# A change to a kernel

A Trainium2 kernel in raw Bass. Each change is traced through the code before it is run; then its result is given, and at the end why.

## The inputs

From the reference program:

~~~python
kernel_name = 'mk_gnn_ffn_d2_gnn_r16_70a71f'
~~~

The reference program's inputs, by name, type and shape:

~~~text
x: float32 [6250, 256]
src: int32 [100000]
dst: int32 [100000]
edge_attr_64: float32 [100000, 64]
L0_gnn_u: float32 [64, 128]
L0_gnn_W1: float32 [448, 512]
L0_gnn_b1: float32 [512]
L0_gnn_W2: float32 [512, 256]
L0_gnn_b2: float32 [256]
L0_ffn_Wr: float32 [256, 8]
L0_ffn_br: float32 [8]
L0_ffn_W1: float32 [8, 256, 512]
L0_ffn_b1: float32 [8, 512]
L0_ffn_W2: float32 [8, 512, 256]
L0_ffn_b2: float32 [8, 256]
L0_ffn_gamma: float32 [256]
L0_ffn_beta: float32 [256]
L1_gnn_W: float32 [256, 256]
L1_ffn_gate_w: float32 [256, 8]
L1_ffn_gate_b: float32 [8]
L1_ffn_w1: float32 [8, 256, 1024]
L1_ffn_b1: float32 [8, 1024]
L1_ffn_w2: float32 [8, 1024, 256]
L1_ffn_b2: float32 [8, 256]
~~~

## The kernel

This version passes the check below. Parts that the changes do not touch are left out, as marked.

~~~python
import concourse.bass as bass
from concourse import mybir
from contextlib import ExitStack
NODES, EDGES, D, DE, DG = 6250, 100000, 256, 64, 128
P = 125
T, ET = NODES // P, EDGES // P
GT = 2
G, N = T // GT, GT * P
EB = 10
B = ET // EB
K = 5
HID0, HID1, HID2 = 512, 512, 1024
E, CAP = 8, 977
SLOTS = 1000
ST = SLOTS // P
# ... lines 16 to 21 left out
TB = -(-NODES // BR)
# ... lines 23 to 28 left out
ND = 5
# ... lines 30 to 47 left out
NB = NODES + 128
# ... lines 49 to 66 left out
XW = D + 3
EPS = 1e-5
FMAX = 3.4028234663852886e38
class Steps:
    def __init__(self, sem=None):
        self.sem, self.base, self.k = sem, 0, 0
    def up(self):
        self.k += 1
        return 1
    def value(self):
        return self.base + self.k
def in_turns(eng, steps, body, total, head, tail, unit, first=0):
    per = 0
    for g in range(first, first + head):
        had = steps.value()
        body(g)
        per = steps.value() - had
    start = steps.value()
    with eng.Fori((first + head) // unit, (total - tail) // unit) as i:
        for s in range(unit):
            g = i * unit + s
            steps.base, steps.k = start + (g - first - head) * per, 0
            body(g, s)
            assert steps.k == per
    steps.base, steps.k = start + (total - tail - first - head) * per, 0
# ... lines 92 to 100 left out
def build(nc, a, out):
    f32, f32r, bf16, i32, u32 = mybir.dt.float32, mybir.dt.float32r, mybir.dt.bfloat16, mybir.dt.int32, mybir.dt.uint32
    ALU, ACT, AX = mybir.AluOpType, mybir.ActivationFunctionType, mybir.AxisListType.X
    ctx = ExitStack()
    with ctx:
        def sb(name, shape, dt=f32):
            return ctx.enter_context(nc.sbuf_tensor(name, shape, dt))
        def sem(name):
            return ctx.enter_context(nc.semaphore(name))
        place = {}
        def area(name, shape):
            place[name] = -(-nc.sbuf_base // 32) * 32
            return sb(name, shape)
        def dram(name, rows, cols):
            return nc.dram_tensor(name, (rows, cols), f32, kind="Internal").ap()
        sorted_rows = [dram(f"sorted{c}", CG[c] * GA * BR, RW) for c in range(len(CB))]
        node_sum = [dram(f"node_sum{k}", NODES + P, D) for k in range(K)]
        hid_x = nc.dram_tensor("hid_x", (G, 128, 4 * N), f32, kind="Internal").ap()
        h_rows = dram("h_rows", NODES, D)
        h_parts = dram("h_parts", TB * BR, 2 * D)
        ends_kept = dram("ends_kept", P, 3 * ET)
        tab_kept = dram("tab_kept", BR, 2 * ND * TB + ND)
        sorted_ends = nc.dram_tensor("sorted_ends", (BR, 2, KS), f32, kind="Internal").ap()
        x3_rows = dram("x3_rows", NODES, XW)
        x_area = area("x", [128, T * D])
        x = x_area[0:P, :].rearrange("p (t d) -> p t d", t=T)
        big = area("big", [128, T * D])
        mid = area("mid", [128, 10240])
        hT = area("hT", [128, 2, 8, N])
        xg_area = area("xg", [P, 2 * GT * D])
        xg = xg_area[:, :].rearrange("p (s t d) -> p s t d", s=2, t=GT)
# ... lines 132 to 138 stand in the diff
        KEPT = 3 * ET
# ... lines 140 to 147 stand in the diff
        ones = ones_all[0:P, :]
        iota_f = sb("lo_iota", [128, 2 * P])
        lo_iota = iota_f[0:P, :]
        hi_iota = sb("hi_iota", [P, T])
        e_iota = sb("e_iota", [P, E])
        n_iota = sb("n_iota", [P, T])
        spare = sb("spare", [P, 1])
        not_first = sb("not_first", [P, P])
        dup = sb("dup", [P, 2, EB])
        windows = sb("windows", [1, 2 * B])
        met = sb("met", [P, 1])
        in_order = sb("in_order", [1, 1], i32)
        away = sb("away", [P, 2, EB])
        iota_i = sb("iota_i", [128, 2 * P], i32)
        neg_half = sb("neg_half", [P, T])
        stat = sb("stat", [P, 2, GT, 6])
        mv = sb("mv", [P, 2, GT, 2])
        var = sb("var", [P, 2, GT])
        rstd = sb("rstd", [P, 2, GT])
        stat2 = sb("stat2", [P, 2, GT, 6])
        mv2 = sb("mv2", [P, 2, GT, 2])
        var2 = sb("var2", [P, 2, GT])
        rstd2 = sb("rstd2", [P, 2, GT])
        stat5 = sb("stat5", [P, 5, 6])
        mv5 = sb("mv5", [P, 5, 2])
        mv1 = sb("mv1", [P, T, 2])
        rstd1 = sb("rstd1", [P, T])
        cnt = sb("cnt", [P, T])
# ... lines 176 to 186 left out
        rt_id = sb("rt_id", [1, E], u32)
# ... lines 188 to 202 left out
        rowb, o = cut(big, P, 0, 2 * EB * P)
        S, o = cut(big, P, o, 2 * EB * P)
        SL, o = cut(big, P, o, EB * P)
        SL = SL.rearrange("p (t q) -> p t q", t=EB)
        rowb = rowb.bitcast(i32).rearrange("p (s t q) -> p s t q", s=2, t=EB)
        S = S.rearrange("p (s t q) -> p s t q", s=2, t=EB)
        bk_count = big[0:P, 0:EB * max(CB) * TB]
        pos = big[0:P, 12000:12000 + ET]
        bk_hot = mid[0:P, 0:EB * max(CB) * TB // 2].bitcast(bf16)
        src_i = xTg[0:P, :, :, :].rearrange("p a c n -> p (a c n)")[:, 0:ET].bitcast(i32)
        src_hi = big[0:P, 11000:11000 + EB * max(CB)]
# ... lines 214 to 222 left out
        quo_i = quo_i.bitcast(i32)
        place_words, o = cut(ends, 1, o, WP * NGA)
        place_words = place_words.bitcast(i32)
        step_off, o = cut(ends, TB, o, 2)
        dst_i = big[0:P, 9800:9800 + DB * EB].bitcast(i32)
        dst_p = big[0:P, 10200:10200 + DB * EB]
        btab = big[:, 11200:11200 + 2 * ND * TB + ND]
        first_words = big[0:1, 11700:11700 + ND * TB].bitcast(i32)
        assert o <= 2 * 8 * N
        va = [area_.rearrange("p (t d) -> p t d", t=EB) for area_ in (
            yb[:, :, :, :].rearrange("p s t d -> p (s t d)")[:, 0:EB * RW], wk_area[0:P, 0:EB * RW],
            xh[:, :, :, :].rearrange("p s t d -> p (s t d)")[:, 0:EB * RW], mid[0:P, 9386:9386 + EB * RW])]
        to_row = [idx_a[:, 0, :], idx_a[:, 1, :], idx_b[:, 0, :], idx_b[:, 1, :]]
        rows2, o = cut(big, BR, 0, NS * GA * RW)
        node_hot, _ = cut(big, BR, o, 2 * GA * BR)
        rows2 = rows2.rearrange("p (s t d) -> p s t d", s=NS, t=GA)
        node_hot = node_hot.rearrange("p (s t q) -> p s t q", s=2, t=GA)
        ohl, o = cut(big, P, o, CT * P)
        ohh, o = cut(big, P, o, CT * T)
# ... lines 242 to 245 left out
        hl_i = mid[0:P, 2 * ET:3 * ET].bitcast(i32)
        hl_w = mid[0:P, 3 * ET:4 * ET]
        raw_i = mid[0:100, 7200:9200].bitcast(i32).rearrange("t (k c p) -> t k c p", k=2, c=8)
# ... lines 249 to 263 left out
        xnT = big[:, 0:2 * NODES].rearrange("p (c n) -> p c n", c=2)
# ... lines 265 to 281 left out
        acc = big[0:P, 0:T * D].rearrange("p (t d) -> p t d", t=T)
        accT = big[:, 0:2 * NB].rearrange("p (c n) -> p c n", c=2)
# ... lines 284 to 300 left out
        at_words, o = cut(hT_flat, 1, o, NHB)
        at_words = at_words.bitcast(i32)
        range_words, o = cut(hT_flat, 1, o, len(RANGES) + 1)
        range_words = range_words.bitcast(i32)
        assert o <= 4000
        kept_lo = xTg[:, :, :, :].rearrange("p a c n -> p (a c n)")[:, 0:KS]
        idx4 = idx_a[:, :, :].rearrange("p s (j k) -> p (s j) k", j=2)
        tab_in = ends[:, 2800:2800 + 2 * ND * TB + ND]
        near = ps[:, 6, 0:500]
        tab = mid[0:P, 0:2 * K * GT * D].rearrange("p (s k t d) -> p s k t d", s=2, k=K, t=GT)
        row3 = xg_area[:, 16 * T:(16 + XW - D) * T].rearrange("p (t c) -> p t c", t=T)
        lo_hot, o = cut(big, P, 0, 2 * EB * P)
        hi_hot, o = cut(big, P, o, 2 * EB * E * ST)
        lo_hot = lo_hot.rearrange("p (s t q) -> p s t q", s=2, t=EB)
        hi_hot = hi_hot.rearrange("p (s t q) -> p s t q", s=2, t=EB)
        slot_token, slot_none, slot_from, slot_to = (wk_area[0:P, k * E * ST:(k + 1) * E * ST] for k in range(4))
        slot_from, slot_to = slot_from.bitcast(u32), slot_to.bitcast(u32)
        gate = big[0:P, 8240:8240 + 10 * T * E].rearrange("p (k q) -> p k q", k=10)
        gate3 = gate.rearrange("p k (t e) -> p k t e", t=T)
        g50 = xg[:, :, :, :].rearrange("p s t d -> p (s t d)")[:, 0:16 * T].rearrange("p (k t) -> p k t", k=16)
        prob = row3[:, :, PROB - D]
        acc_gate = wk_area[0:P, 0:2 * T * E].rearrange("p (t c e) -> p t c e", t=T, c=2)
        x_gate = yb[:, :, :, :].rearrange("p s t d -> p (s t d)")[:, 0:T * E]
        x_now = xh[:, 0, 0, :]
        xT1 = ends[:, KEPT:KEPT + 2 * P].rearrange("p (c n) -> p c n", c=2)
        id_gw = hT_flat[:, 3608:3608 + 2 * IW].rearrange("p (c n) -> p c n", c=2)
        tile_end, gate_sum = g50[:, 14, 0:E], g50[:, 15, 0:E]
        from_idx = idx_a[:, :, 0:ST]
# ... lines 329 to 335 stand in the diff
        xT_lo = over("xT_lo", "x", 4000, [128, 2, 2, N])
        h_whole = x_area[:, 5000:5000 + 8 * N].rearrange("p (m n) -> p m n", m=8)
        w1_hi = [over("w1_hi0", "x", 7000, [128, 2, HID2]), over("w1_hi1", "big", XE, [128, 2, HID2])]
        w2_hi = [over("w2_hi0", "x", 7000 + 2 * HID2, [128, 8, D]), over("w2_hi1", "big", XE + 2 * HID2, [128, 8, D])]
        w1_lo = over("w1_lo", "mid", 0, [128, 2, 2, HID2])
        w2_lo = over("w2_lo", "mid", 4096, [128, 2, 8, D])
        xT_hi = over("xT_hi", "xTg", 0, [128, 2, 2, N])
        nanw = mid[0:P, 8192:8192 + 4 * GT * D].rearrange("p (k t d) -> p k t d", k=4, t=GT)
        x_in = a["x"].rearrange("(t p) d -> p t d", p=P)
        out_v = out.rearrange("(t p) d -> p t d", p=P)
        attr = [a["edge_attr_64"][CFIRST[c] * EB * P:(CLAST[c] + 1) * EB * P, :].rearrange("(p i) d -> p i d", p=P) for c in range(len(CB))]
        src_in = [a["src"][CFIRST[c] * EB * P:(CLAST[c] + 1) * EB * P].rearrange("(p i) -> p i", p=P) for c in range(len(CB))]
        dst_in = [a["dst"][CFIRST[c] * EB * P:(CLAST[c] + 1) * EB * P].rearrange("(p i) -> p i", p=P) for c in range(ND)]
        sorted_v = [t.rearrange("(p t) d -> p t d", p=BR) for t in sorted_rows]
        sorted_z = [t.rearrange("(p t) d -> p (t d)", p=BR) for t in sorted_rows]
        h_v = h_rows.rearrange("(t p) d -> p t d", p=P)
        hp_v = h_parts[0:NODES, :].rearrange("(t p) d -> p t d", p=P)
        ns_v = [t[0:NODES, :].rearrange("(t p) d -> p t d", p=P) for t in node_sum]
        x3_v = x3_rows.rearrange("(t p) d -> p t d", p=P)
        s_dve, s_pool = sem("dve_steps"), sem("pool_steps")
        s_raw, s_x, s_wA, s_cst, s_wB, s_b2r = sem("raw_ends_in"), sem("x_in"), sem("wA_in"), sem("small_in"), sem("wB_in"), sem("b2rows_in")
        s_start, s_zreg = sem("zeros_then_floats_set"), [sem(f"region_zeroed{k}") for k in range(5)]
        s_src = [sem(f"src_in{k}") for k in range(2)]
        s_hist, s_histp, s_pos, s_words = sem("bucket_args"), sem("bucket_products"), sem("positions_set"), sem("place_words_set")
        s_col, s_put = sem("low_column_set"), [sem(f"edge_rows_put{k}") for k in range(NV)]
        s_csel, s_cmm = sem("count_onehots_set"), sem("counts_in_psum")
        s_srow, s_hot2, s_a2 = [sem(f"sorted_rows_in{i}") for i in range(NS)], sem("node_onehots_set"), sem("bucket_sums_in_psum")
        s_const = sem("constants_set")
# ... lines 364 to 393 left out
        s_xe, s_wE = [sem(f"slot_rows_in{i}") for i in range(2)], [sem(f"wE_in{i}") for i in range(2)]
# ... lines 395 to 412 left out
        QN = E * ST // GT
        QE = ST // GT
        HALF = (2, 3, 6, 7)
        HALF0 = (2, 3, 6, 1)
        def chunk_of(b):
            return max(c for c in range(len(CB)) if CFIRST[c] <= b)
        def of_expert(e, es, j):
            return (e, es, j) if j < QE else (e + 1, 1 - es, j - QE)
        def weight_piece(k, w1_, w2_):
            return w1_[:, k, :] if k < 2 else w2_[:, 4 * (k - 2):4 * (k - 1), :]
        block = ctx.enter_context(nc.Block())
        @block.sync
        def _(sp):
            steps = Steps()
            def load_ends(c):
                sp.dma_start(src_i[:, CFIRST[c] * EB:(CLAST[c] + 1) * EB], src_in[c]).then_inc(s_src[min(c, 1)], 16)
                if c < ND:
                    sp.dma_start(dst_i[:, CFIRST[c] * EB:(CLAST[c] + 1) * EB], dst_in[c]).then_inc(s_src[min(c, 1)], 16)
            def load_block(b):
                c, k = chunk_of(b), b % NV
                if b >= NV:
                    sp.wait_ge(s_put[k], 16 * EB * (b // NV))
                i = (b - CFIRST[c]) * EB
                sp.dma_start(va[k][:, :, 0:DE], attr[c][:, i:i + EB, :]).then_inc(s_va[k], 16)
            def zero_region(c, j):
                sp.dma_start(sorted_z[c][:, j * GA * RW:(j + 1) * GA * RW], z[:, 0:GA * RW]).then_inc(s_zreg[ZSEM[c]], 16)
            def load_hidden(g, s=None):
                s = g % 2 if s is None else s
                if not (isinstance(g, int) and g < 2):
                    sp.wait_ge(s_h1e, g * 2 - 2)
                sp.dma_start(hx[:, s], hid_x[bass.ds(g, 1)].rearrange("a p (m n) -> p (a m) n", m=4)).then_inc(s_hxin[s], 16)
            load_ends(0)
            load_block(0)
            for c in range(1, len(CB)):
                load_ends(c)
            sp.wait_ge(s_zreg[0], 16 * CG[0])
            for b in range(1, NV):
                load_block(b)
            for j in range(ZHALF):
                zero_region(1, j)
            sp.dma_start(raw_i[:, 0], a["src"].rearrange("(c t p) -> t c p", c=8, p=P)).then_inc(s_raw, 16)
            sp.dma_start(raw_i[:, 1], a["dst"].rearrange("(c t p) -> t c p", c=8, p=P)).then_inc(s_raw, 16)
            sp.dma_start(h_parts[NODES:TB * BR, :], z[0:TB * BR - NODES, 0:2 * D]).then_inc(s_kept, 16)
            regions = [(c, j) for c in range(2, len(CB)) for j in range(CG[c])]
            for b in range(NV, B):
                load_block(b)
                for _ in range(1 + b % 2):
                    if regions:
                        zero_region(*regions.pop(0))
                if b == WEIGHTS_AT:
                    sp.wait_ge(s_rawT, 1)
                    w1 = a["L0_gnn_W1"]
                    sp.dma_start(wA1x, w1[0:D, :].rearrange("(c p) f -> p c f", p=128)).then_inc(s_wA, 16)
                    sp.dma_start(wU, w1[D + DE:D + DE + DG, :]).then_inc(s_wA, 16)
                    sp.dma_start(wA1e, w1[D:D + DE, :]).then_inc(s_wA, 16)
                    sp.dma_start(wA2, a["L0_gnn_W2"].rearrange("(c p) d -> p c d", p=128)).then_inc(s_wA, 16)
            sp.wait_ge(s_hxw, 16 * G)
            load_hidden(0)
            load_hidden(1)
            sp.wait_ge(s_sched, 1)
            sp.dma_start(ends_kept, ends[0:P, 0:KEPT]).then_inc(s_kept, 16)
            sp.dma_start(tab_kept, btab).then_inc(s_kept, 16)
            sp.wait_ge(s_kset, ND * TB)
# ... lines 476 to 543 left out
                    sp.dma_start(x3_v[p, n, 0:D], x[p, n, :]).then_inc(s_rows[s], 16)
                    sp.dma_start(out_v[p, n, :], x[p, n, :]).then_inc(s_base, 16)
            def load_weights(e, s):
                sp.dma_start(w1E[:, s], a["L1_ffn_w1"][bass.ds(e, 1)].rearrange("a (c p) f -> p (a c) f", p=128)).then_inc(s_wE[s], 16)
                sp.dma_start(w2E[:, s], a["L1_ffn_w2"][bass.ds(e, 1)].rearrange("a (c p) d -> p (a c) d", p=128)).then_inc(s_wE[s], 16)
            def load_biases(e, s):
                with nc.allow_non_contiguous_dma(reason="a bias as a column"):
                    sp.dma_start(b1E[:, s], a["L1_ffn_b1"][bass.ds(e, 1)].rearrange("a (c p) -> p (a c)", p=128)).then_inc(s_wE[s], 16)
                sp.dma_start(b2E[:, s], a["L1_ffn_b2"][bass.ds(e, 1)].rearrange("a d -> (a d)").partition_broadcast(P)).then_inc(s_wE[s], 16)
            sp.wait_ge(s_upd, UPD + 1)
            for e in range(2):
                load_weights(e, e)
            in_turns(sp, steps, store_x3, G, 2, 3, 2)
            for e in range(2):
                load_biases(e, e)
            sp.wait_ge(s_gate, 2)
            with nc.allow_non_contiguous_dma(reason="three columns of the experts' rows"):
                for p in ROW_PARTS:
                    sp.dma_start(x3_v[p, :, D:XW], row3[p]).then_inc(s_prob, 16)
            def load_expert(e, s=None):
                s = e % 2 if s is None else s
                sp.wait_ge(s_y5, (e - 1) * QE)
                load_weights(e, s)
                load_biases(e, s)
            in_turns(sp, steps, load_expert, E, 0, 2, 2, first=2)
            for s in range(2):
                sp.wait_ge(s_sc[s], 16 * GT * QN // 2)
            sp.wait_ge(s_base, PW * G)
        @block.scalar
        def _(act):
            steps = Steps()
            act.wait_ge(s_start, 1)
            act.wait_ge(s_va[0], 16)
            for j in range(CG[0]):
                act.dma_start(sorted_z[0][:, j * GA * RW:(j + 1) * GA * RW], z[:, 0:GA * RW]).then_inc(s_zreg[ZSEM[0]], 16)
            def low_column(b):
                c, k, n = chunk_of(b), b % NV, slice(b * EB, (b + 1) * EB)
                if b == CFIRST[c]:
                    act.wait_ge(s_pos, c + 1)
                if b >= NV:
                    act.wait_ge(s_put[k], 16 * EB * (b // NV))
                act.activation(va[k][:, :, CW:CW + 1], src_lo[:, n].unsqueeze(2), ACT.Copy)
                if b < DB:
                    act.activation(va[k][:, :, CW + 1:RW], dst_p[:, n].unsqueeze(2), ACT.Copy)
                act.activation(to_row[k], pos[:, n], ACT.Copy).then_inc(s_col, 1)
            for b in range(NV):
                low_column(b)
            for j in range(ZHALF, CG[1]):
                act.dma_start(sorted_z[1][:, j * GA * RW:(j + 1) * GA * RW], z[:, 0:GA * RW]).then_inc(s_zreg[ZSEM[1]], 16)
            def row(name):
                return a[name].partition_broadcast(P)
            with nc.allow_non_contiguous_dma(reason="biases and u[0] as columns"):
                act.dma_start(b1A[:, :], a["L0_gnn_b1"].rearrange("(c p) -> p c", p=128)).then_inc(s_cst, 16)
                act.dma_start(u0[:, :], a["L0_gnn_u"][0:1, :].rearrange("a p -> p a")).then_inc(s_cst, 16)
            act.dma_start(b2A[:, :], row("L0_gnn_b2")).then_inc(s_cst, 16)
            act.dma_start(wr[:, :, :], a["L0_ffn_Wr"].rearrange("(c p) e -> p c e", p=128)).then_inc(s_cst, 16)
            act.dma_start(rt[:, 0, :], a["L0_ffn_br"].rearrange("(a e) -> a e", a=1)).then_inc(s_cst, 16)
            act.dma_start(gamma[:, :], row("L0_ffn_gamma")).then_inc(s_cst, 16)
            act.dma_start(beta[:, :], row("L0_ffn_beta")).then_inc(s_cst, 16)
            act.dma_start(wG[:, :, :], a["L1_gnn_W"].rearrange("(c p) e -> p c e", p=128)).then_inc(s_cst, 16)
            act.dma_start(gw[:, :, :], a["L1_ffn_gate_w"].rearrange("(c p) e -> p c e", p=128)).then_inc(s_cst, 16)
            act.dma_start(gb[:, :], row("L1_ffn_gate_b")).then_inc(s_cst, 16)
            for b in range(NV, XH_AT):
# ... lines 607 to 733 left out
            def ln1_again(g, s):
                if not (isinstance(g, int) and g < 2):
                    act.wait_ge(s_yr, YR + g - 1)
                for t in range(GT):
                    n = bass.ds(g * GT + t, 1)
                    i_ = act.activation(yb[:, s, t, :], x[:, n, :].rearrange("p a d -> p (a d)"), ACT.Identity, bias=ln1_bias[:, n], scale=rstd1[:, n])
# ... lines 740 to 872 left out
                        i_ = act.activation(h_whole[:, m, :], ps[:, HALF[i], m % 2 * N:(m % 2 + 1) * N], ACT.Relu, bias=b1E[:, es, m:m + 1])
                    i_.then_inc(s_h5e, 1)
                    if i:
                        hi(i - 1)
                hi(3)
            def expert(e, es=None):
                last = isinstance(e, int) and e == E - 1
                es = e % 2 if es is None else es
                for j in range(QE):
                    q, s = e * QE + j, j % 2
                    if not (last and j == QE - 1):
                        hidden5(q + 1, 1 - s, of_expert(e, es, j + 1)[1])
                    if not (last and j >= QE - 2):
                        T5_hi(q + 2, s)
                    if 1 <= j <= 2 and not last:
                        act.wait_ge(s_wE[1 - es], uses(e + 1, 1 - es, 64))
                        for k in range(2 * j - 2, 2 * j):
                            split_weights(e + 1, 1 - es, k)
            act.wait_ge(s_base, PW * G)
            for i in range(2):
                act.wait_ge(s_rows[i], PW * ((G + 1 - i) // 2))
            act.wait_ge(s_wE[0], 64)
            for k in range(4):
                split_weights(0, 0, k)
            T5_hi(0, 0)
            T5_hi(1, 1)
            hidden5(0, 0, 0)
            in_turns(act, steps, expert, E, 2, 2, 2)
# ... lines 901 to 906 stand in the diff
            nc.gpsimd.memset(ones_all[:, :], 1.0).then_inc(s_pool, steps.up())
            nc.gpsimd.memset(neg_half[:, :], -0.5).then_inc(s_pool, steps.up())
            for k in range(NV):
                nc.gpsimd.memset(va[k][:, :, DE:CW], 1.0).then_inc(s_pool, steps.up())
            nc.gpsimd.iota(iota_i[:, :], [[1, 2 * P]], base=0, channel_multiplier=0).then_inc(s_pool, steps.up())
            pool.wait_ge(s_pool, steps.value())
            nc.gpsimd.affine_select(out=ident[:, :], in_=ident[:, :], compare_op=ALU.not_equal, fill=1.0, base=0,
                                    pattern=[[-1, 128]], channel_multiplier=1).then_inc(s_pool, steps.up())
            nc.gpsimd.affine_select(out=before[:, :], in_=before[:, :], compare_op=ALU.is_ge, fill=1.0, base=0,
                                    pattern=[[-1, P]], channel_multiplier=1).then_inc(s_pool, steps.up())
            nc.gpsimd.affine_select(out=not_first[:, :], in_=not_first[:, :], compare_op=ALU.is_ge, fill=1.0, base=0,
                                    pattern=[[1, P]], channel_multiplier=-1).then_inc(s_pool, steps.up())
            nc.gpsimd.tensor_copy(iota_f[:, :], iota_i[:, :]).then_inc(s_pool, steps.up())
            nc.gpsimd.tensor_copy(hi_iota[:, :], iota_i[0:P, 0:T]).then_inc(s_pool, steps.up())
            nc.gpsimd.tensor_copy(e_iota[:, :], iota_i[0:P, 0:E]).then_inc(s_pool, steps.up())
            pool.wait_ge(s_pool, steps.value())
            nc.gpsimd.iota(iota_i[:, 0:T], [[P, T]], base=0, channel_multiplier=1).then_inc(s_pool, steps.up())
            pool.wait_ge(s_pool, steps.value())
            nc.gpsimd.tensor_copy(n_iota[:, :], iota_i[0:P, 0:T]).then_inc(s_pool, steps.up())
            nc.gpsimd.tensor_scalar(spare[:, :], iota_i[0:P, 0:1], float(NODES), None, ALU.add).then_inc(s_const, 1)
            def put_rows(b, k, c):
                pool.wait_ge(s_va[k], b * 4 + (16 - 4 * k))
                pool.wait_ge(s_col, b + 1)
                pool.nop(nofuse=True)
                for i in range(EB):
                    nc.gpsimd.indirect_dma_start(sorted_rows[c], bass.IndirectOffsetOnAxis(to_row[k][:, i:i + 1], 0), va[k][:, i, :], None).then_inc(s_put[k], 16)
            def put_blocks(c, first, last):
                with pool.Fori(first // NV, last // NV) as i:
                    for k in range(NV):
                        put_rows(i * NV + k, k, c)
            def root(ready, done, n, out_, in_):
                pool.wait_ge(ready, n)
                nc.gpsimd.tensor_tensor(out_, in_, neg_half[:, 0:in_.shape[1]], ALU.pow).then_inc(done, 1)
# ... lines 940 to 951 left out
            nc.gpsimd.tensor_tensor(dis[:, :], deg[:, :], neg_half[:, :], ALU.pow).then_inc(s_pool, steps.up())
            pool.wait_ge(s_pool, steps.value())
# ... lines 954 to 986 left out
            def gather_in_order(hb, s=None):
# ... lines 988 to 992 left out
                for i in range(HW):
                    nc.gpsimd.indirect_dma_start(mg4[:, s, i, :], None, h_rows, bass.IndirectOffsetOnAxis(idx4[:, s, i:i + 1], 0)).then_inc(s_gk[s], 16)
            def gather(b, s):
# ... lines 996 to 999 left out
                for i in range(EB):
                    nc.gpsimd.indirect_dma_start(mg[:, s, i, :], None, h_rows, bass.IndirectOffsetOnAxis(idx_a[:, s, i:i + 1], 0)).then_inc(s_gk[2 * s + i // HW], 16)
            def messages(b, s=None):
                s = b % 2 if s is None else s
                if not (isinstance(b, int) and b == B - 1):
                    gather(b + 1, 1 - s)
                pool.wait_ge(s_mcp, b + 1)
                for i in range(EB):
                    k = i % K
                    if not (isinstance(b, int) and b == 0 and i < K):
                        pool.wait_ge(s_mt[k], b * (16 * EB // K) + 16 * (i // K))
                    pool.nop(nofuse=True)
                    nc.gpsimd.indirect_dma_start(node_sum[k], bass.IndirectOffsetOnAxis(idx_b[:, s, i:i + 1], 0),
                                                 ms[:, s, i, :], None, compute_op=ALU.add).then_inc(s_mt[k], 16)
            with pool.If_eq(pool.to_reg(pool.value_load(in_order[0:1, 0:1], min_val=0, max_val=1)), 1):
                in_turns(pool, steps, gather_in_order, NHB, 4, 4, 4)
            with pool.Else():
                pool.wait_ge(s_fzd, 16 * 8 * K)
                gather(0, 0)
                in_turns(pool, steps, messages, B, 2, 2, 2)
            root(s_v3, s_r3, 1, row3[:, :, 1:2].rearrange("p t a -> p (t a)"), rstd1[:, :])
            def hidden_lo(q, s):
                if not (isinstance(q, int) and q < 2):
                    pool.wait_ge(s_o5, q - 1)
                for i in range(4):
                    m = slice(2 * i, 2 * i + 2)
                    pool.wait_ge(s_hhi, q * 4 + (i + 1))
                    nc.gpsimd.tensor_tensor(h_lo[:, s, m, :], h_whole[:, m, :], h_hi[:, s, m, :].bitcast(f32), ALU.subtract).then_inc(s_hlo, 1)
            def scatter_results(q, es, j):
# ... lines 1029 to 1039 stand in the diff
                for j in range(QE):
                    q, s = e * QE + j, j % 2
                    if not (fixed and e == E - 1 and j == QE - 1):
                        hidden_lo(q + 1, 1 - s)
                    if not (fixed and e == E - 1):
                        if j == 0:
                            pool.wait_ge(s_from, e + 2)
                        pool.wait_ge(s_xn, q + 3)
                        pool.nop(nofuse=True)
                        gather_rows(1 - es, j)
                    if not (fixed and q == 0):
                        scatter_results(q - 1, es if j else 1 - es, j - 1 if j else QE - 1)
            for i in range(2):
                pool.wait_ge(s_rows[i], PW * ((G + 1 - i) // 2))
            pool.wait_ge(s_prob, PW)
            pool.wait_ge(s_from, 1)
            pool.nop(nofuse=True)
            for j in range(QE):
                if j >= 2:
                    pool.wait_ge(s_xe[j % 2], 16 * GT)
                    pool.nop(nofuse=True)
                gather_rows(0, j)
            pool.wait_ge(s_base, PW * G)
            hidden_lo(0, 0)
            in_turns(pool, steps, expert, E, 2, 2, 2)
            scatter_results(QN - 1, (E - 1) % 2, QE - 1)
        @block.vector
        def _(dve):
            v = nc.vector
            st = Steps(s_dve)
            unsorted = Steps(s_dvf)
            def settle(c=st):
                dve.wait_ge(c.sem, c.value())
            def settle_fixed():
                settle()
                dve.nop(nofuse=True)
            v.memset(z, 0.0).then_inc(s_start, 1)
            v.memset(bk_ends[:, 0:1], 0.0).then_inc(s_dve, st.up())
            v.memset(bk_ge[:, 2 * P:], 1.0).then_inc(s_dve, st.up())
            def high_low(hi_, lo_, whole, quo_i_, quo_w_):
                v.tensor_scalar(quo_i_, whole, 1.0 / P, None, ALU.mult).then_inc(s_dve, st.up())
                settle()
                v.tensor_copy(hi_, quo_i_).then_inc(s_dve, st.up())
                settle()
                v.scalar_tensor_tensor(lo_, hi_, -float(P), whole, ALU.mult, ALU.add).then_inc(s_dve, st.up())
                settle()
                for sign, op, bound in ((-1.0, ALU.is_lt, 0.0), (1.0, ALU.is_ge, float(P))):
                    v.tensor_scalar(quo_w_, lo_, bound, sign, op, ALU.mult).then_inc(s_dve, st.up())
                    settle()
                    v.tensor_tensor(hi_, hi_, quo_w_, ALU.add).then_inc(s_dve, st.up())
                    v.scalar_tensor_tensor(lo_, quo_w_, -float(P), lo_, ALU.mult, ALU.add).then_inc(s_dve, st.up())
                    settle()
            def positions(c):
                n, nt = EB * CB[c], GA * CG[c]
                cols = slice(CFIRST[c] * EB, (CLAST[c] + 1) * EB)
                hot = bk_hot[:, 0:TB * n].rearrange("p (h i) -> p h i", h=TB)
                count = bk_count[:, 0:TB * n].rearrange("p (h i) -> p h i", h=TB)
                total, full, rest, tiles, rows, starts = (bk_one[:, i:i + 1] for i in range(6))
                part, tile_ = quo_i[:, 0:n], quo_w[:, 0:n]
                dve.wait_ge(s_src[min(c, 1)], 16 * (len(CB) + ND - 2) if c else 32)
                if c < ND:
                    v.tensor_scalar(dst_p[:, cols], dst_i[:, cols], 1.0, None, ALU.add).then_inc(s_dve, st.up())
                v.tensor_scalar(part, src_i[:, cols], 7, None, ALU.logical_shift_right).then_inc(s_dve, st.up())
                v.tensor_scalar(tile_.bitcast(i32), src_i[:, cols], BR - 1, None, ALU.bitwise_and).then_inc(s_dve, st.up())
                settle()
                v.tensor_copy(src_hi[:, 0:n], part).then_inc(s_dve, st.up())
                v.tensor_copy(src_lo[:, cols], tile_.bitcast(i32)).then_inc(s_dve, st.up())
# ... lines 1107 to 1134 left out
                base = ps[0:P, 5, 64:64 + TB]
                v.scalar_tensor_tensor(base, ps[0:P, 5, 0:TB], -1.0 - FAR, bk_ends[:, 0:TB], ALU.add, ALU.subtract).then_inc(s_dve, st.up())
# ... lines 1137 to 1139 left out
                v.tensor_tensor(count, count, base.unsqueeze(2).to_broadcast([P, TB, n]), ALU.add).then_inc(s_dve, st.up())
# ... lines 1141 to 1196 left out
            v.tensor_copy(raw_f, raw_i).then_inc(s_start, 1)
# ... lines 1198 to 1284 left out
            def by_turns(body, total, c, first_turn=0):
                body(total[0], 0, total[0] // 2 + 1)
                had = c.value()
                body(total[0] + 1, 1, total[0] // 2 + 1)
                per, start = c.value() - had, c.value()
                with dve.Fori(total[0] // 2 + 1, total[1] // 2) as i:
                    for s in range(2):
                        c.base, c.k = start + (i * 2 + s - 2 - total[0]) * per, 0
                        body(i * 2 + s, s, i + 1)
                        assert c.k == per
                c.base, c.k = start + (total[1] - total[0] - 2) * per, 0
# ... lines 1296 to 1321 left out
            def mlp(g, s=None):
# ... lines 1323 to 1330 left out
                v.tensor_tensor(yb[:, s], ps[0:P, 4 + s, :].rearrange("p (t d) -> p t d", t=GT),
                                b2A[:, :].unsqueeze(1).to_broadcast([P, GT, D]), ALU.add).then_inc(s_o0e, 1)
                dve.wait_ge(s_o0e, g + 1)
                v.tensor_tensor(xs, xs, yb[:, s], ALU.add).then_inc(s_dve, st.up())
# ... lines 1335 to 1347 left out
            v.tensor_scalar(mean[:, :], mean[:, :], 1.0 / NODES, None, ALU.mult).then_inc(s_router, 1)
# ... lines 1349 to 1363 left out
            v.tensor_scalar(rt[:, 6, :], rt[:, 3, :], float(NODES), None, ALU.mult).then_inc(s_dve, st.up())
# ... lines 1365 to 1400 left out
            def ffn0(g, s=None):
# ... lines 1402 to 1404 left out
                y, z = yb[:, s], wk[:, 0]
# ... lines 1406 to 1437 left out
            def add_window(hb, s):
                word = dve.value_load(at_words[0:1, bass.ds(hb, 1)], min_val=0, max_val=NODES)
                word = nc.s_assert_within(word, 0, NODES, skip_runtime_bounds_check_because="a window starts at a node")
# ... lines 1441 to 1473 left out
            sorted_.base = TABS
            def in_order_sums():
# ... lines 1476 to 1481 left out
                for r, (w, chunks, off) in enumerate(RANGES):
                    base = tab_in[:, 2 * ND * TB + chunks[0]:2 * ND * TB + chunks[0] + 1]
                    v.tensor_scalar(range_words[0:1, r:r + 1], base[0:1, :], float(off), None, ALU.add).then_inc(s_tabs, sorted_.up())
                    v.tensor_scalar(less_base[:, r:r + 1], base, -1.0, -(FARM + off + 1.0), ALU.mult, ALU.add).then_inc(s_tabs, sorted_.up())
# ... lines 1486 to 1533 left out
            def msg_select(b, s, turn):
# ... lines 1535 to 1541 left out
                v.tensor_copy(idx_a[:, s, :], src_f[:, bass.ds(b * EB, EB)]).then_inc(c.sem, c.up())
                v.tensor_tensor(S[:, s], rowb[:, s], col.unsqueeze(2).to_broadcast([P, EB, P]), ALU.is_equal).then_inc(c.sem, c.up())
                settle(c)
                rows_to_add(s, col, idx_b[:, s, :], s_dsel, c)
            def sum_tables(g, s, turn):
                c = unsorted
                dve.wait_ge(s_drow[s], turn * (16 * K) + 16 * (B // 2))
                for k in range(1, K):
                    o_ = acc[:, bass.ds(g * GT, GT), :] if k == K - 1 else yb[:, s]
                    v.tensor_tensor(o_, tab[:, s, 0] if k == 1 else yb[:, s], tab[:, s, k], ALU.add).then_inc(
# ... lines 1552 to 1556 left out
            v.memset(big[:, 0:2 * NB], 0.0).then_inc(s_dve, st.up())
# ... lines 1558 to 1631 left out
            tt(gate3[:, 9], g50[:, 5, :].unsqueeze(2).to_broadcast([P, T, ST]), tile_end.unsqueeze(1).to_broadcast([P, T, ST]), ALU.is_ge)
            red(g50[:, 7, :], gate3[:, 9], ALU.add)
            v.scalar_tensor_tensor(g50[:, 8, :], g50[:, 7, :], -float(P), g50[:, 5, :], ALU.mult, ALU.add).then_inc(s_dve, st.up())
            v.scalar_tensor_tensor(g50[:, 9, :], g50[:, 4, :], float(ST), g50[:, 7, :], ALU.mult, ALU.add).then_inc(s_dve, st.up())
# ... lines 1636 to 1640 left out
            for c in range(T // EB):
# ... lines 1642 to 1645 left out
                v.tensor_tensor(hi_, lo_iota[:, 1:1 + E * ST].unsqueeze(1).to_broadcast([P, EB, E * ST]),
                                g50[:, 11, n].unsqueeze(2).to_broadcast([P, EB, E * ST]), ALU.is_equal).then_inc(s_dve, st.up())
# ... lines 1648 to 1650 left out
                v.tensor_tensor(hi_, hi_, g50[:, 12, n].unsqueeze(2).to_broadcast([P, EB, E * ST]), ALU.mult).then_inc(s_hot, 1)
            dve.wait_ge(s_grk, T // EB + 1)
            v.tensor_copy(slot_token, ps[0:P, 4, 0:E * ST]).then_inc(s_dve, st.up())
            settle()
            ts(slot_none, slot_token, 0.0, float(NODES + 1), ALU.is_equal, ALU.mult)
            v.scalar_tensor_tensor(slot_to, slot_token, -1.0, slot_none, ALU.add, ALU.add).then_inc(s_dve, st.up())
            ts(slot_from, slot_token, -1.0, 0.0, ALU.add, ALU.max)
            v.tensor_copy(from_idx[:, 0, :], slot_from[:, 0:ST]).then_inc(s_from, 1)
# ... lines 1659 to 1666 left out
            def slot_rows(q, s, es, j):
                if not (isinstance(q, int) and q < 2):
                    dve.wait_ge(s_t5, q - 1)
                for t in range(GT):
                    row = xe[:, es, GT * j + t, :]
                    i_ = v.tensor_scalar(xh[:, s, t, :], row[:, 0:D], row[:, MEAN:MEAN + 1], row[:, RSTD:RSTD + 1], ALU.subtract, ALU.mult)
                i_.then_inc(s_xn, 1)
            def expert_out(e, es=None):
                fixed = isinstance(e, int)
                es = e % 2 if es is None else es
                for j in range(QE):
                    s = j % 2
                    q = e * QE + j
                    y, r = yb[:, s], nanw
                    last = fixed and e == E - 1
                    if j == 0:
                        v.tensor_copy(out_idx[:, es, :], slot_to[:, bass.ds(e * ST, ST)]).then_inc(s_dve, st.up())
                        settle()
                        if not last:
                            v.tensor_copy(from_idx[:, 1 - es, :], slot_from[:, bass.ds((e + 1) * ST, ST)]).then_inc(s_from, 1)
# ... lines 1687 to 1691 left out
                    if not (last and j >= QE - 3):
                        _, es3, j3 = of_expert(e, es, j + 3)
                        dve.wait_ge(s_xe[1 - s], uses(q + 3, 1 - s, 16 * GT))
# ... lines 1695 to 1699 left out
                    for t in range(GT):
                        i_ = v.tensor_scalar(r[:, 1, t, :], r[:, 0, t, :], xe[:, es, GT * j + t, PROB:PROB + 1], None, ALU.mult)
# ... lines 1702 to 1712 left out
                    v.copy_predicated(y, r[:, 3].bitcast(u32), r[:, 1]).then_inc(s_dve, st.up())
                    settle()
                    v.tensor_tensor(y, y, xe[:, es, GT * j:GT * (j + 1), 0:D], ALU.add).then_inc(s_y5, 1)
                    dve.wait_ge(s_y5, q + 1)
            for k in range(4):
                split_weights(0, 0, k)
            dve.wait_ge(s_xe[0], 16 * GT)
            slot_rows(0, 0, 0, 0)
            dve.wait_ge(s_xe[1], 16 * GT)
            slot_rows(1, 1, 0, 1)
            T5_lo(0, 0)
            T5_lo(1, 1)
            dve.wait_ge(s_xe[0], 2 * 16 * GT)
            slot_rows(2, 0, 0, 2)
            in_turns(dve, st, expert_out, E, 2, 2, 2)
        @block.tensor
        def _(pe):
            steps = Steps()
            mm, tr = nc.tensor.matmul, nc.tensor.transpose
            def bucket_products(c):
                pe.wait_ge(s_hist, 3 * c + 1)
                mm(ps[0:TB, 4, 0:1], bk_cnt, ones[:, 0:1], start=True, stop=True).then_inc(s_histp, 1)
                pe.wait_ge(s_hist, 3 * c + 2)
                mm(ps[0:P, 5, 0:TB], bk_one[:, 4:5].to_broadcast([TB, P]), before[0:TB, 0:TB], start=True, stop=False)
                mm(ps[0:P, 5, 0:TB], before[:, :], bk_cnt, start=False, stop=True)
                mm(ps[0:TB, 4, 8:9], before[0:TB, 0:TB], bk_one[:, 3:4], start=True, stop=True).then_inc(s_histp, 1)
                pe.wait_ge(s_hist, 3 * c + 3)
                if c < ND:
                    mm(ps[:, 4, 64:64 + TB], bk_one[:, 3:4].to_broadcast([TB, BR]), ident[0:TB, 0:TB], start=True, stop=True)
                    mm(ps[:, 4, 128:128 + TB], bk_one[:, 5:6].to_broadcast([TB, BR]), ident[0:TB, 0:TB], start=True, stop=True)
                mm(ps[0:1, 6, 0:GA * CG[c]], step_off[:, 0:1], bk_ge[:, 0:GA * CG[c]], start=True, stop=True).then_inc(s_histp, 1)
            pe.wait_ge(s_const, 1)
            for c in range(len(CB)):
                bucket_products(c)
            pe.wait_ge(s_start, 2)
            for k in range(2):
                for c in range(8):
                    i_ = tr(ps[0:P, 2 * k + c // 4, (c % 4) * 100:(c % 4 + 1) * 100], raw_f[:, k, c, :], ident[0:100, 0:100])
            i_.then_inc(s_rawT, 1)
            pe.wait_ge(s_sch, 1)
            mm(ps[:, 3, 0:2 * B], ones[0:1, 0:1].to_broadcast([1, 128]), windows[:, :], start=True, stop=True).then_inc(s_schp, 1)
            pe.wait_ge(s_sch, 2)
            mm(ps[0:1, 4, 16:17], met[:, :], ones[:, 0:1], start=True, stop=True).then_inc(s_schp, 1)
            pe.wait_ge(s_wA, 64)
            pe.wait_ge(s_cst, 160)
            for m in range(4):
                i_ = mm(ps[:, 5, m:m + 1], wU[:, m * 128:(m + 1) * 128], u0[:, :], start=True, stop=True)
            i_.then_inc(s_bA, 1)
            def T0(g, s):
                pe.wait_ge(s_x0, g + 1)
                if not (isinstance(g, int) and g < 2):
                    pe.wait_ge(s_t0e, g - 1)
                for t in range(GT):
                    for c in range(2):
                        i_ = tr(ps[:, s, c * N + t * P:c * N + (t + 1) * P], xg[:, s, t, c * 128:(c + 1) * 128], ident[0:P, 0:P])
                i_.then_inc(s_t0, 1)
            def hidden_x(g, s):
                pe.wait_ge(s_t0e, g + 1)
                for m in range(4):
                    if isinstance(g, int) and g == 0 and m < 2:
                        pe.wait_ge(s_bAset, 1)
                    else:
                        pe.wait_ge(s_hx, g * 4 + (m - 1))
                    for c in range(2):
                        i_ = mm(ps[:, 5 + m % 2, 0:N], wA1x[:, c, m * 128:(m + 1) * 128], xTg[:, s, c, :], start=(c == 0), stop=(c == 1))
                    i_.then_inc(s_h0, 1)
# ... lines 1779 to 2044 left out
            for c in range(T // EB):
                pe.wait_ge(s_hot, c + 1)
                for i in range(EB):
                    i_ = mm(ps[0:P, 4, 0:E * ST], lo_hot[:, c % 2, i, :], hi_hot[:, c % 2, i, :],
# ... lines 2049 to 2105 left out
def kernel(**inputs):
# ... lines 2107 to 2116 left out
    out = nc.dram_tensor("out_0", (NODES, D), mb.dt.float32, kind="ExternalOutput").ap()
    build(nc, aps, out)
    return run(nc, [arrays], core_ids=[0]).results[0]["out_0"]
~~~

## The check

Each version is built for the chip and then run in the instruction-level simulator with its race detector on. The run must end, and the outputs must be finite and agree with the reference within bounds. A version can fail by a data race, a semaphore race, a deadlock, NaN or inf, wrong values, a read of memory that it has not written, or a refusal by the build. The simulator fills memory that was never written with NaN and refuses most reads of bytes that still belong to an earlier tile.

## Change 1, to the kernel above

~~~diff
--- before.py
+++ after.py
@@ -132,7 +132,8 @@
         inv = sb("inv", [BR, TB])
         xh = sb("xh", [P, 2, GT, D])
         xTg = area("xTg", [128, 2, 2, N])
-        yb = sb("yb", [P, 2, GT, D])
+        yb_all = sb("yb", [128, 2, GT, D])
+        yb = yb_all[0:P, :, :, :]
         wk_area = sb("wk", [P, 2 * GT * D])
         wk = wk_area[:, :].rearrange("p (s t d) -> p s t d", s=2, t=GT)
         ends = area("ends", [128, 2 * 8 * N])
@@ -140,8 +141,9 @@
         src_f, dst_f = ends[0:P, 0:ET], ends[0:P, ET:2 * ET]
         not_dst = ends[0:P, 2 * ET:KEPT]
         aT = ends[0:DE, KEPT:KEPT + 2 * N].rearrange("p (s n) -> p s n", s=2)
-        idx_a = sb("idx_a", [P, 2, EB], u32)
-        idx_b = sb("idx_b", [P, 2, EB], u32)
+        from_all = sb("idx_a", [128, 2, EB], u32)
+        to_all = sb("idx_b", [128, 2, EB], u32)
+        idx_a, idx_b = from_all[0:P, :, :], to_all[0:P, :, :]
         ident = sb("ident", [128, 128])
         before = sb("before", [P, P])
         ones_all = sb("ones", [128, P])
@@ -329,7 +331,8 @@
         out_idx = idx_b[:, :, 0:ST]
         XE = -(-2 * ST * XW // 8) * 8
         assert XE + 2 * HID2 + 8 * D <= 8240
-        xe = big[0:P, 0:2 * ST * XW].rearrange("p (s t d) -> p s t d", s=2, t=ST)
+        xe_all = big[:, 0:2 * ST * XW].rearrange("p (s t d) -> p s t d", s=2, t=ST)
+        xe = xe_all[0:P, :, :, :]
         w1E = mid[:, 0:2 * 2 * HID2].rearrange("p (s c f) -> p s c f", s=2, c=2)
         w2E = mid[:, 4096:4096 + 2 * 8 * D].rearrange("p (s c d) -> p s c d", s=2, c=8)
         h_lo = over("h_lo", "x", 0, [128, 2, 8, N])
@@ -901,6 +904,10 @@
         @block.gpsimd
         def _(pool):
             steps = Steps()
+            nc.gpsimd.iota(from_all[:, :, :].rearrange("p s j -> p (s j)").bitcast(i32), [[0, 2 * EB]], base=0, channel_multiplier=0).then_inc(s_pool, steps.up())
+            nc.gpsimd.iota(to_all[:, :, :].rearrange("p s j -> p (s j)").bitcast(i32), [[0, 2 * EB]], base=NODES, channel_multiplier=0).then_inc(s_pool, steps.up())
+            nc.gpsimd.memset(yb_all[:, :, :, :], 0.0).then_inc(s_pool, steps.up())
+            pool.wait_ge(s_pool, steps.value())
             nc.gpsimd.memset(ident[:, :], 0.0).then_inc(s_pool, steps.up())
             nc.gpsimd.memset(not_first[:, :], 0.0).then_inc(s_pool, steps.up())
             nc.gpsimd.memset(before[:, :], 0.0).then_inc(s_pool, steps.up())
@@ -1029,11 +1036,11 @@
                 pool.wait_ge(s_y5, q + 1)
                 pool.nop(nofuse=True)
                 for t in range(GT):
-                    nc.gpsimd.indirect_dma_start(out, bass.IndirectOffsetOnAxis(out_idx[:, es, GT * j + t:GT * j + t + 1], 0), yb[:, j % 2, t, :],
+                    nc.gpsimd.indirect_dma_start(out, bass.IndirectOffsetOnAxis(to_all[:, es, GT * j + t:GT * j + t + 1], 0), yb_all[:, j % 2, t, :],
                                                  None, bounds_check=NODES - 1, oob_is_err=False).then_inc(s_sc[j % 2], 16)
             def gather_rows(es, j):
                 for t in range(GT * j, GT * (j + 1)):
-                    nc.gpsimd.indirect_dma_start(xe[:, es, t, :], None, x3_rows, bass.IndirectOffsetOnAxis(from_idx[:, es, t:t + 1], 0)).then_inc(s_xe[j % 2], 16)
+                    nc.gpsimd.indirect_dma_start(xe_all[:, es, t, :], None, x3_rows, bass.IndirectOffsetOnAxis(from_all[:, es, t:t + 1], 0)).then_inc(s_xe[j % 2], 16)
             def expert(e, es=None):
                 fixed = isinstance(e, int)
                 es = e % 2 if es is None else es
~~~

### Trace

1. The diff, hunk by hunk.
- Hunk 1: `yb` becomes the first 125 partitions of a new 128-partition `yb_all`, [128, 2, 2, 256] fp32.
- Hunk 2: `idx_a` and `idx_b` become 125-partition views of `from_all` and `to_all`, [128, 2, 10] u32.
- Hunk 3: `xe_all` is `big[:, 0:2*ST*XW]` on 128 partitions, and `xe` is its first 125.
- Hunk 4: at the head of the gpsimd queue come an iota of zeros into `from_all`, an iota of 6250 into `to_all`, a memset of `yb_all` to 0.0, and a wait on `s_pool`.
- Hunk 5: the scatter uses `to_all` and `yb_all`; the gather uses `from_all` and `xe_all`.

2. Space and names. The Bass notes say that a tensor with fewer partitions still reserves its bytes on all 128, so 125 to 128 partitions costs nothing. `yb`, `idx_a` and `idx_b` are now access patterns, not handles. Later uses such as `yb[:, s]`, `yb[:, :, :, :].rearrange(...)`, `idx_a[:, 0, :]` and `idx_b[:, :, 0:ST]` are indexing and rearranging. `big[:, ...].rearrange(...)` followed by indexing (`xe_all[0:P, :, :, :]`) is the same kind of use. No name is missing: `from_idx` and `out_idx` still derive from `idx_a` and `idx_b`.

3. Operands of the new instructions. Each iota writes SBUF seen as i32, [128, 20], with step 0 and constant bases 0 and 6250. gpsimd also issues `nc.gpsimd.iota(iota_i[:, :], [[1, 2 * P]], base=0, channel_multiplier=0)`, so the arguments differ in a step of 0, in the count and, for `to_all`, in the base. The memset targets SBUF, start partition 0. No PSUM is touched. The Trainium skill does not say anything against a step of 0 in an iota.

4. Semaphore counts on gpsimd. The three additions raise `s_pool` to 3, and `pool.wait_ge(s_pool, steps.value())` waits for 3. Later waits use `steps.value()`, which now includes the 3. For example, the next printed wait comes after memsets of `ident`, `not_first`, `before`, `ones_all`, `neg_half`, those for `NV` buffers, and one iota; each counts through `steps.up()`. The printed uses by other engines wait on `s_const`, not on `s_pool`. No count drifts in the printed lines.

5. Who else touches the index buffers early? `to_row = [idx_a[:, 0, :], ...]` is written by ACT in `low_column`, after `act.wait_ge(s_pos, c + 1)`. Can ACT write before the iota has landed? DVE's `positions(0)` needs products from PE, and PE begins with `pe.wait_ge(s_const, 1)`. `s_const` is incremented by the gpsimd `tensor_scalar` on `spare`, issued after gpsimd has waited for `s_pool` several times. The line in `positions` that raises `s_pos` and its wait on `s_histp` are left out, but `v.scalar_tensor_tensor(base, ps[0:P, 5, 0:TB], ...)` reads that product. The iotas thus precede ACT's writes, provided that the unseen wait is there.

6. Who else touches `yb_all` early? The alias list says `va = [... yb[:, :, :, :].rearrange("p s t d -> p (s t d)")[:, 0:EB * RW], ...]`, so `va[0]` is the first `EB * RW` = 10·RW words of `yb` on partitions 0 to 124. `yb` holds 1024 words per partition, and the memset covers all of them on 128 partitions. The overlap is therefore the whole of `va[0]`.

7. The first writer of `va[0]` on the sync queue. The order there is `load_ends(0)`, then `load_block(0)`. In `load_block(0)`: c = 0, k = 0, and `if b >= NV:` is false for b = 0, so `sp.wait_ge(s_put[k], ...)` is not issued. `load_ends(0)` holds only two `dma_start` calls. The next instruction is `sp.dma_start(va[k][:, :, 0:DE], attr[c][:, i:i + EB, :]).then_inc(s_va[k], 16)`, writing 10 runs of 64 words on 125 partitions. The printed sync queue has no wait before it.

8. Does anything on the gpsimd side order the memset against that DMA? The memset is the third gpsimd instruction, and only the two iotas stand before it; no wait on `s_va[0]` is there. It raises `s_pool`, which the sync engine never waits for in the printed lines. Engines are independent and synchronise only through semaphores, as the Trainium skill's architecture overview states. Does the Block entry help? It starts both queues; it does not order instructions inside them. So the pair is unordered in both directions, and both write the same bytes: word 0 of partition 0, for instance, gets 0.0 from one and edge_attr data from the other.

9. Did the earlier kernel have such a pair? Its memset `va[k][:, :, DE:CW]` starts at column 64, while the DMA covers columns 0 to 63 of each row. Those are disjoint bytes. The full-width memset of `yb_all` removes that separation. That older memset is itself now issued after the wait on the new ones, so gpsimd does not disturb the columns of ones.

10. Blocks 1 to 3. They follow `sp.wait_ge(s_zreg[0], 16 * CG[0])` and use `wk`, `xh` and `mid`, which the additions do not touch. Only `va[0]` is hit.

11. The gather on 128 partitions. Rows 125 to 127 of `from_all` hold 0 unless overwritten, and the printed writers of `idx_a` reach only 125 partitions. They fetch row 0 of `x3_rows`, which is complete after the waits on `s_rows` and `s_prob`. The destination is `big` partitions 125 to 127, columns 0 to 2·ST·XW = 2·8·259 = 4144. `w1_hi[1]` starts at `XE` = 4144, so no overlap follows. Earlier users of `big` on 128 partitions, such as `accT` and `xnT`, come before the routing that raises `s_from`; their last readers are in lines left out.

12. The scatter on 128 partitions. Rows 125 to 127 of `to_all` hold 6250, above `bounds_check=NODES - 1` = 6249, and `oob_is_err=False` drops them. The source bytes in `yb_all` there are 0.0, and printed writers of `yb` cover only 125 partitions. This part holds.

13. Weighing. The gather and scatter widening looks sound on the printed lines. The initial memset of `yb_all` against the sync DMA into `va[0]` is unordered on every schedule, at the very start, and the race detector is on. Should the memset land later, zeros would also replace edge attributes, but the unordered pair is met first. The forecast is a data race on `yb`.

Verdict before the run: it fails with a data race (chance of passing: 4 in 100).

### Result

The version failed with a data race.

~~~text
RaceCondition: Single-core race (core 0)
WRITE(yb) without proper synchronization with prior op WRITE(yb) which is Pool instruction #8, but this WRITE is only synchronized with Pool instructions through #4. The current op is SDMA packets on HWDGE queue of SP (qSPDynamicHW) engines 0,1,2,3,4 (#2 on engine 0).
Prior Instruction I-7911 :  PL Memset out=[dt.float32@yb_set:[[1024, 128], [1, 1024]]] mode=Const constant=0  update:S[pool_steps]++1
Current Instruction I-74 :  SP DMACopy out=[dt.float32@yb_set:[[1024, 125], [67, 10], [1, 64]]] in=[dt.float32@in_edge_attr_64_set:[[2560, 125], [64, 10], [1, 64]]] queue=qSPDynamicHW mode=Copy oob_is_err=True cce_op=AluOpType.bypass single_packet=False ant_dge_precooked=True  update:S[edge_attr_in0]+=16
~~~

## Trying a fix

Steps 7 and 8 found this fault. The prior WRITE is the `Memset` of `yb` over [1024, 128]; the current one is I-74, SP's load of 10 runs of 64 words into `va[0]`, ordered only through Pool instruction #4, while the memset is #8. The load needs a wait on `s_pool` for 3.

~~~diff
--- before.py
+++ after.py
@@ -446,4 +446,5 @@
                 sp.dma_start(hx[:, s], hid_x[bass.ds(g, 1)].rearrange("a p (m n) -> p (a m) n", m=4)).then_inc(s_hxin[s], 16)
             load_ends(0)
+            sp.wait_ge(s_pool, 3)
             load_block(0)
             for c in range(1, len(CB)):
~~~

The first three increments of `s_pool` are the two iotas and the memset, so a count of 3 means that the zeros have landed before `va[0]` is loaded. Gpsimd waits for the same 3 before it raises `s_pool` again, so later increments are ordered after the counted ones. No cycle arises, since gpsimd waits for nothing from SP there. What remains is a hidden conflict on partitions 125 to 127 of `big`, whose last readers are not printed. Chance of passing: 84 in 100.

The patched version passed the check.

The patched version passed, so the wait on `s_pool` for 3 cures the race on `yb`, and the run showed no conflict on partitions 125 to 127 of `big`; it was not run on a chip. The whole change is kept. Given up is the overlap of the clear with block 0's load and with everything behind it on the sync queue. The end loads for `c` from 1 on do not touch `yb`, so they could be issued before the wait.

## Why change 1 failed

The rule is that two writes of the same bytes by different queues need a semaphore path between them, and the Trainium skill says that engines are ordered only through semaphores. Before the change the Pool memset of `va[0]` covered `DE:CW` and the load `0:DE`, so disjoint columns protected a load that had no wait in front of it.

A chip is exposed too: a late memset would replace block 0's attributes with zeros (not run).

The trace in hindsight. The trace's forecast was right. Step 7 decided it: sync has no wait before `load_block(0)`; step 8 added that the memset raises only `s_pool`. Recounting 2·8·259 = 4144, already a multiple of 8, confirms `XE`. Step 5 leans on unseen `s_pos` and `s_histp` lines, and step 11 on the unseen last readers of `big`. The failing run does not settle those or the widened gather and scatter; the patched version keeps both, which supports steps 11 and 12 in the simulator only.

To carry over. When a clear is widened to a whole buffer, list every alias of that buffer and check that the first accesses through each alias, DMA loads at a queue's head included, are ordered after the clear, by a wait of their own or through a chain of semaphores over other engines.
